# A change to a kernel

A Trainium2 kernel in Tile. Each change is traced through the code before it is run; then its result is given, and at the end why.

## The inputs

From the reference program:

~~~python
kernel_name = 'mk_perceiver_d2_seqx_r2_13f1aa'
~~~

The reference program's inputs, by name, type and shape:

~~~text
x: float32 [16, 64, 512]
ctx_1024: float32 [16, 1601, 512]
mask_Bx1xSxS2_bk1: bool [16, 1, 64, 1601]
L0_xattn_w_sim: float32 [1536]
L0_xattn_b_sim: float32 [1]
L0_xattn_W_qv: float32 [2048, 512]
L0_xattn_b_qv: float32 [512]
L0_attn_Wq: float32 [512, 512]
L0_attn_bq: float32 [512]
L0_attn_Wk: float32 [512, 512]
L0_attn_bk: float32 [512]
L0_attn_Wv: float32 [512, 512]
L0_attn_bv: float32 [512]
L0_attn_Wo: float32 [512, 512]
L0_attn_bo: float32 [512]
L0_ffn_router_w: float32 [512, 8]
L0_ffn_router_b: float32 [8]
L0_ffn_routed_w1: float32 [8, 512, 256]
L0_ffn_routed_w3: float32 [8, 512, 256]
L0_ffn_routed_w2: float32 [8, 256, 512]
L0_ffn_shared_w1: float32 [2, 512, 256]
L0_ffn_shared_w3: float32 [2, 512, 256]
L0_ffn_shared_w2: float32 [2, 256, 512]
L1_xattn_Wq: float32 [512, 512]
L1_xattn_bq: float32 [512]
L1_xattn_Wk: float32 [512, 512]
L1_xattn_bk: float32 [512]
L1_xattn_Wv: float32 [512, 512]
L1_xattn_bv: float32 [512]
L1_xattn_Wo: float32 [512, 512]
L1_xattn_bo: float32 [512]
L1_attn_Wq: float32 [512, 512]
L1_attn_Wk: float32 [512, 512]
L1_attn_Wv: float32 [512, 512]
L1_attn_lq1: float32 [16]
L1_attn_lq2: float32 [16]
L1_attn_lk1: float32 [16]
L1_attn_lk2: float32 [16]
L1_attn_Wo: float32 [512, 512]
L1_attn_bo: float32 [512]
L1_attn_ln1_g: float32 [512]
L1_attn_ln1_b: float32 [512]
L1_attn_ln2_g: float32 [512]
L1_attn_ln2_b: float32 [512]
L1_attn_W1: float32 [2048, 512]
L1_attn_b1: float32 [2048]
L1_attn_W2: float32 [512, 2048]
L1_attn_b2: float32 [512]
L1_ffn_w1: float32 [2048, 512]
L1_ffn_conv_w: float32 [2048, 1, 3]
L1_ffn_conv_b: float32 [2048]
L1_ffn_w2: float32 [512, 2048]
~~~

## The kernel

This version passes the check below. Parts that the changes do not touch are left out, as marked.

~~~python
import math
from contextlib import ExitStack
import concourse.bass as bass
import concourse.tile as tile
from concourse import mybir
from concourse.bass import ds, ts
from concourse.masks import make_identity
from concourse._compat import with_exitstack
F32 = mybir.dt.float32
U8 = mybir.dt.uint8
BF16 = mybir.dt.bfloat16
AF = mybir.ActivationFunctionType
ALU = mybir.AluOpType
AX = mybir.AxisListType
PSUM = bass.MemoryType.PSUM
P = 128
B, S, D, S2 = 16, 64, 512, 1601
NT = B * S // P
NH = 2
TH = NT // NH
NC = D // P
KT = [(k * P, min(P, S2 - k * P)) for k in range((S2 + P - 1) // P)]
KN = [(n * 512, min(512, S2 - n * 512)) for n in range((S2 + 511) // 512)]
NEXP, NSH, FFE = 8, 2, 256
FF = 2048
NF = FF // P
HX, HDX = 16, 32
HA, DA = 16, 16
LAMBDA_INIT = 0.8 - 0.6 * math.exp(-0.3)
# ... lines 30 to 32 left out
_COLS = {}
_n = 0
for _name, _w in (
    ("sim_w1", NC), ("sim_w2", NC), ("sim_w3", NC), ("a0_bq", NC), ("a0_bk", NC),
    ("x1_bq", NC), ("x1_bk", NC), ("x1_bv", NC), ("ln1_g", NC), ("ln1_b", NC),
    ("ln2_g", NC), ("ln2_b", NC), ("b1", NF), ("conv_b", NF), ("conv_w", 3 * NF),
):
    _COLS[_name] = (_n, _w)
    _n += _w
NCOLS = _n
_ROWS = {n: i for i, n in enumerate(("b_qv", "a0_bv", "a0_bo", "x1_bo", "a1_bo", "a1_b2"))}
# ... lines 44 to 51 stand in the diff
    r = pool.tile([P, D], F32, tag="row_" + name, name="row_" + name, bufs=1)
    i = _ROWS[name]
    g.nc.sync.dma_start(out=r, in_=g.rows[i : i + 1, :].to_broadcast([P, D]))
    return r
def col(g, name, i):
    at, n = _COLS[name]
    return g.cols[:, at + i : at + i + 1]
def mm(g, tag="mm"):
    return g.ps.tile([P, 512], F32, tag=tag, name="ps_" + tag, bufs=g.psbufs[tag])
def evac(g, out, in_):
    g.turn ^= 1
    if g.turn:
        g.nc.scalar.copy(out, in_)
    else:
        g.nc.vector.tensor_copy(out, in_)
# ... lines 67 to 74 left out
def ln_stats(g, pool, tiles):
    nc = g.nc
    n = len(tiles)
    mv = pool.tile([P, n, 2], F32, tag=f"ln_mv{n}", name="ln_mv")
    for i, t in enumerate(tiles):
        st = pool.tile([P, 6], F32, tag="ln_st", name="ln_st")
        nc.vector.bn_stats(st, t)
        nc.vector.bn_aggr(mv[:, i, :], st)
    return mv, rstd_of(g, pool, mv[:, :, 1], n)
def ln_apply(g, out, in_, stats, i):
    mv, r = stats
    g.nc.vector.tensor_scalar(
        out, in_, mv[:, i, 0:1], r[:, i : i + 1], ALU.subtract, ALU.mult
    )
def transpose4(g, src):
    pt = mm(g, tag="tp").rearrange("p (c x) -> p c x", c=NC)
    for c in range(NC):
        g.nc.tensor.transpose(pt[:, c, :], src[:, ts(c, P)], g.ident)
    return pt
def norm_half(g, small, upool, tpool, h, keep=False):
    stats = ln_stats(g, small, [g.x[t] for t in range(h * TH, (h + 1) * TH)])
    uT = tpool.tile([P, NC, 512], F32, tag="uT", name="uT")
    us = []
    for i in range(TH):
        u = upool.tile([P, D], F32, tag="u", name="u")
        ln_apply(g, u, g.x[h * TH + i], stats, i)
        evac(g, uT[:, :, ts(i, P)], transpose4(g, u))
        us.append(u)
    return us, uT
def mm_k(g, out, lhs, rhs, n=NC):
    for c in range(n):
        g.nc.tensor.matmul(out, lhsT=lhs(c), rhs=rhs(c), start=(c == 0), stop=(c == n - 1))
def softmax_rows(g, small, p):
    nc = g.nc
    negm = small.tile([P, 1], F32, tag="negm", name="negm")
    nc.vector.tensor_reduce(negm, p, AX.X, ALU.max, negate=True)
    rs = small.tile([P, 1], F32, tag="rs", name="rs")
    nc.scalar.activation(p, p, AF.Exp, bias=negm, accum_out=rs)
    nc.vector.reciprocal(rs, rs)
    return negm, rs
def load_ctx_T(g, pool, b, n):
    k0, w = KN[n]
    tag = "ctxT" if w == 512 else "ctxT_tail"
    t = pool.tile([P, NC, w], F32, tag=tag, name=tag, bufs=None if w == 512 else 2)
    g.nc.sync.dma_start(
        out=t, in_=g.ctx_T[b, :, k0 : k0 + w].rearrange("(c p) k -> p c k", p=P)
    )
    return t
def transpose_keys(g, pool, p):
    out = []
    for n, (k0, w) in enumerate(KN):
        pt = mm(g, tag="tp").rearrange("p (c x) -> p c x", c=4)
        pT = pool.tile([P, 4, P], F32, tag="pT", name="pT")
        blocks = (w + P - 1) // P
        for j in range(blocks):
            kw = min(P, w - j * P)
            g.nc.tensor.transpose(pt[:kw, j, :], p[:, k0 + j * P : k0 + j * P + kw], g.ident)
            out.append(pT[:kw, j, :])
        kw = min(P, w)
        evac(g, pT[:kw, :blocks, :], pt[:kw, :blocks, :])
    return out
def residual(g, small, t, ps, row):
    tmp = small.tile([P, D], F32, tag="res", name="res")
    g.nc.vector.tensor_tensor(tmp, ps, row, ALU.add)
    g.nc.gpsimd.tensor_tensor(g.x[t], g.x[t], tmp, ALU.add)
def l0_xattn(g, d):
    nc, tc = g.nc, g.tc
    with ExitStack() as es:
        pool = lambda n, k, **kw: es.enter_context(tc.tile_pool(name=n, bufs=k, **kw))
        one = pool("x0_one", 1)
# ... lines 145 to 151 stand in the diff
        spool = pool("x0_s", 1)
        brow = load_row(g, one, "b_qv")
        bsim = g.misc[:, 8:9]
        wqv = []
        same = one.tile([P, P], F32, tag="same", name="same")
        nc.gpsimd.memset(same, 0.0)
        nc.gpsimd.memset(same[0:S, 0:S], 1.0)
        nc.gpsimd.memset(same[S:P, S:P], 1.0)
# ... lines 160 to 166 stand in the diff
                    encW[:, c, :], encT[:, c, :], col(g, "sim_w3", c), col(g, "sim_w2", c),
                    ALU.mult, ALU.add,
                )
            hqT = tpool.tile([P, NC, 512], F32, tag="hqT", name="hqT", bufs=1)
            mcol = small.tile([P, TH], F32, tag="mcol", name="mcol")
            def similarity(i):
                t = h * TH + i
                p = ppool.tile([P, S2], F32, tag="p", name="p")
                for n, (k0, w) in enumerate(KN):
                    ps = mm(g)
                    cT = [load_ctx_T(g, kpool, 2 * t + j, n) for j in range(2)]
                    for c in range(NC):
                        for j in range(2):
                            nc.tensor.matmul(
                                ps[ts(j, S), :w],
                                lhsT=encW[:, c, ds(i * P + j * S, S)], rhs=cT[j][:, c, :],
# ... lines 183 to 191 left out
                negm, rs = softmax_rows(g, small, p)
# ... lines 193 to 196 left out
            def attended(i, p, rs):
                t = h * TH + i
                pT = transpose_keys(g, ptpool, p)
                po = mm(g, tag="acc")
                for n, (k0, w) in enumerate(KN):
                    kb = (w + P - 1) // P
                    kw = min(P, w)
# ... lines 204 to 252 left out
            for i in range(TH):
                t = h * TH + i
                eT, qT = encT[:, :, ts(i, P)], hqT[:, :, ts(i, P)]
# ... lines 256 to 265 left out
                nc.vector.tensor_tensor(f3, eT, pc, ALU.mult)
                po = mm(g, tag="acc")
                feats = (eT, qT, f2, f3)
                mm_k(
                    g, po,
                    lambda k: feats[k // NC][:, k % NC, :],
                    lambda k: wqv[k // NC][:, k % NC, :],
                    n=4 * NC,
                )
                residual(g, spool, t, po, brow)
def l0_attn(g, d):
    nc, tc = g.nc, g.tc
    with ExitStack() as es:
        pool = lambda n, k, **kw: es.enter_context(tc.tile_pool(name=n, bufs=k, **kw))
        one = pool("a0_one", 1)
        small = pool("a0_small", 4)
        upool = pool("a0_u", 3)
# ... lines 283 to 289 stand in the diff
        nc.gpsimd.affine_select(
            out=causal, in_=causal, compare_op=ALU.is_ge, fill=-1e30, base=0,
            pattern=[[-1, P]], channel_multiplier=1,
        )
        nc.gpsimd.memset(causal[S:P, 0:S], -1e30)
        for h in range(NH):
            _, uT = norm_half(g, small, upool, tpool, h)
            qT = tpool.tile([P, NC, 512], F32, tag="qT", name="qT")
            kT = tpool.tile([P, NC, 512], F32, tag="kT", name="kT")
            for f in range(NC):
                ps = mm(g)
                mm_k(g, ps, lambda c: wq[:, c, ts(f, P)], lambda c: uT[:, c, :])
                nc.vector.tensor_scalar(
                    qT[:, f, :], ps, col(g, "a0_bq", f), float(D) ** -0.5, ALU.add, ALU.mult
                )
                ps = mm(g)
                mm_k(g, ps, lambda c: wk[:, c, ts(f, P)], lambda c: uT[:, c, :])
                nc.scalar.activation(kT[:, f, :], ps, AF.Identity, bias=col(g, "a0_bk", f))
            vs = []
# ... lines 309 to 314 left out
            ps_, os_ = [], []
            for i in range(TH):
# ... lines 317 to 324 left out
                ps_.append((p, softmax_rows(g, small, p)[1]))
            for i, (p, rs) in enumerate(ps_):
                pt = mm(g, tag="tp")
                nc.tensor.transpose(pt[:, :P], p, g.ident)
                pT = spool.tile([P, P], F32, tag="pT", name="pT")
                nc.scalar.copy(pT, pt[:, :P])
                po = mm(g, tag="acc")
                nc.tensor.matmul(po, lhsT=pT, rhs=vs[i], start=True, stop=True)
                o = spool.tile([P, D], F32, tag="o", name="o", bufs=TH)
                nc.scalar.activation(o, po, AF.Copy, scale=rs)
                os_.append(o)
            for i, o in enumerate(os_):
                oT = spool.tile([P, NC, P], F32, tag="oT", name="oT")
                evac(g, oT, transpose4(g, o))
                py = mm(g, tag="acc")
                mm_k(g, py, lambda c: oT[:, c, :], lambda c: wo[:, c, :])
# ... lines 341 to 346 stand in the diff
        small = pool("f0_small", 2)
        upool = pool("f0_u", 3)
        tpool = pool("f0_t", 2)
        w2pool = pool("f0_w2", 4)
        spool = pool("f0_s", 3)
        rw = one.tile([P, NC, NEXP], F32, tag="rw", name="rw")
        nc.sync.dma_start(out=rw, in_=d["router_w"])
        before = one.tile([P, NEXP, NEXP], F32, tag="before", name="before")
        nc.gpsimd.memset(before, 0.0)
        for e in range(1, NEXP):
# ... lines 357 to 359 left out
        for h in range(NH):
            _, uT = norm_half(g, small, upool, tpool, h)
            uTs.append(uT)
            ps = mm(g, tag="tp")
            pl = ps[:, : TH * NEXP].rearrange("p (t e) -> p t e", t=TH)
# ... lines 365 to 392 left out
        for e in range(NEXP + NSH):
# ... lines 394 to 398 left out
            w2 = w2pool.tile([P, FFE // P, D], F32, tag="w2", name="w2")
            nc.sync.dma_start(out=w2, in_=d["e_w2"][e].rearrange("(c p) n -> p c n", p=P))
            for h in range(NH):
                hT = spool.tile([P, FFE // P, 512], F32, tag="hT", name="hT")
                for f in range(FFE // P):
                    ps1 = mm(g)
                    mm_k(g, ps1, lambda c: w13[:, 0, c, ts(f, P)], lambda c: uTs[h][:, c, :])
                    ps3 = mm(g)
                    mm_k(g, ps3, lambda c: w13[:, 1, c, ts(f, P)], lambda c: uTs[h][:, c, :])
                    si = spool.tile([P, 512], F32, tag="si", name="si")
                    nc.scalar.activation(si, ps1, AF.Silu)
                    nc.vector.tensor_tensor(hT[:, f, :], si, ps3, ALU.mult)
                for i in range(TH):
                    t = h * TH + i
                    po = mm(g, tag="acc")
                    mm_k(
                        g, po, lambda c: hT[:, c, ts(i, P)], lambda c: w2[:, c, :],
                        n=FFE // P,
                    )
                    if e < NEXP:
                        nc.vector.scalar_tensor_tensor(
                            g.x[t], po, gates[h][:, i, e : e + 1], g.x[t], ALU.mult, ALU.add
# ... lines 421 to 520 stand in the diff
        def finish(b, po, rs8):
            t, hb = divmod(b, 2)
            pt = mm(g, tag="tp")
            nc.tensor.transpose(pt[:NP, :P], rs8, g.ident)
            rsT = small.tile([NP, P], F32, tag="rsT", name="rsT")
            nc.vector.tensor_copy(rsT, pt[:NP, :P])
            pr = mm(g, tag="tp")
            for f in range(NC):
                for j in range(2):
                    nc.tensor.matmul(
# ... lines 531 to 540 stand in the diff
                rows = ts(r, HDX)
                nc.vector.tensor_tensor(
                    oT[rows, :, ts(hb, S)], pv[rows, :, r % 2, :], rb[rows], ALU.mult
# ... lines 544 to 673 stand in the diff
                att, att, m.unsqueeze(2).to_broadcast([P, 32, 32]), ALU.subtract
            )
            nc.scalar.activation(att, att, AF.Exp)
# ... lines 677 to 692 stand in the diff
            nc.vector.tensor_scalar(big, big, 1.0, None, ALU.max)
# ... lines 694 to 700 stand in the diff
            nc.vector.scalar_tensor_tensor(inv, inv, EPS, inv, ALU.mult, ALU.mult)
            nc.vector.scalar_tensor_tensor(r, r, 1.0 / 32, inv, ALU.mult, ALU.add)
            nc.vector.tensor_scalar(r, r, 1e-6, None, ALU.max)
            nc.scalar.activation(r, r, AF.Sqrt)
            nc.vector.reciprocal(r, r)
            nc.vector.scalar_tensor_tensor(
                big, big, 2.0**-64 * math.sqrt(32.0), r, ALU.mult, ALU.is_lt
# ... lines 708 to 764 stand in the diff
        pool = lambda n, k, **kw: es.enter_context(tc.tile_pool(name=n, bufs=k, **kw))
        one = pool("f1_one", 1)
        small = pool("f1_small", 4)
        upool = pool("f1_u", 3)
        tpool = pool("f1_t", 2)
        spool = pool("f1_s", 3)
        hpool = pool("f1_h", 1)
        def load(name, k):
            return load_unit(g, d[name][:, ts(k, 512)] if name == "w1T" else d[name][ts(k, 512), :])
        def ternary(name):
            ws = [load(name, k) for k in range(4)]
            part = small.tile([P, 4], F32, tag="wpart", name="wpart")
            for k, w in enumerate(ws):
                nc.vector.tensor_reduce(
                    part[:, k : k + 1], w, AX.XY, ALU.add, apply_absolute_value=True
                )
            ps = mm(g, tag="tp")
            nc.tensor.matmul(ps[:, :4], lhsT=g.ones, rhs=part, start=True, stop=True)
            inv = one.tile([P, 1], F32, tag="inv" + name, name="inv")
            nc.vector.tensor_reduce(inv, ps[:, :4], AX.X, ALU.add)
            nc.vector.tensor_scalar(inv, inv, 1.0 / (D * FF), EPS, ALU.mult, ALU.max)
            sc = one.tile([P, 1], F32, tag="sc" + name, name="sc")
            nc.vector.reciprocal(sc, inv)
            out = []
            for k, w in enumerate(ws):
                wb = one.tile([P, NC, 512], BF16, tag=f"b{name}{k}", name="wb")
                nc.vector.tensor_scalar(w, w, sc, 1.0, ALU.mult, ALU.min)
                nc.vector.tensor_scalar(w, w, -1.0, MAGIC, ALU.max, ALU.add)
# ... lines 793 to 812 left out
        w1, inv1 = ternary("w1T")
        w2, inv2 = ternary("w2T")
        for h in range(NH):
            stats = ln_stats(g, small, [g.x[h * TH + i] for i in range(TH)])
            uT = tpool.tile([P, NC, 512], BF16, tag="uT", name="uT")
            amax = small.tile([P, TH], F32, tag="amax1", name="amax1")
            us = []
# ... lines 820 to 841 left out
            for f in range(NF):
# ... lines 843 to 848 left out
                hs = spool.tile([P, nb, S], F32, tag="hs", name="hs")
# ... lines 850 to 876 left out
            qT = hpool.tile([P, NF, 512], BF16, tag="qT", name="qT")
            for f in range(NF):
                nc.gpsimd.tensor_tensor(sT[:, f, :], sT[:, f, :], scb, ALU.mult)
                nc.vector.tensor_scalar(qT[:, f, :], sT[:, f, :], MAGIC, MAGIC, ALU.add, ALU.subtract)
            for i in range(TH):
                t = h * TH + i
                po = mm(g, tag="acc")
                mm_k(
                    g, po, lambda f: qT[:, f, ts(i, P)],
                    lambda f: w2[f // 4][:, f % 4, :], n=NF,
                )
                o = spool.tile([P, D], F32, tag="out", name="o")
                nc.vector.scalar_tensor_tensor(
                    o, po, inv[:, i : i + 1], g.x[t], ALU.mult, ALU.add
                )
                nc.sync.dma_start(out=out[ts(t, P), :], in_=o)
def start(ctx, tc, d):
    nc = tc.nc
    g = Ctx()
# ... lines 896 to 902 stand in the diff
    for t in range(NT):
        xt = const.tile([P, D], F32, tag=f"x{t}", name="xt")
        nc.sync.dma_start(out=xt, in_=d["x"][ts(t, P), :])
        g.x.append(xt)
    g.ident = const.tile([P, P], F32, tag="ident", name="ident")
    make_identity(nc, g.ident)
    g.ones = const.tile([P, P], F32, tag="ones", name="ones")
    nc.gpsimd.memset(g.ones, 1.0)
    g.cols = const.tile([P, NCOLS], F32, tag="cols", name="cols")
    nc.sync.dma_start(out=g.cols, in_=d["cols"])
    g.misc = const.tile([P, NMISC], F32, tag="misc", name="misc")
    nc.sync.dma_start(out=g.misc, in_=d["misc"].to_broadcast([P, NMISC]))
    return g
@with_exitstack
def perceiver_kernel(ctx: ExitStack, tc: tile.TileContext, d: dict, out: bass.AP):
    g = start(ctx, tc, d)
# ... lines 919 to 926 stand in the diff
    def columns(v):
        return np.asarray(v).reshape(-1, P).T
    a = {}
    a["x"] = np.asarray(i["x"]).reshape(B * S, D)
    a["ctx"] = np.asarray(i["ctx_1024"])
    a["ctx_T"] = a["ctx"].transpose(0, 2, 1)
    a["mask"] = np.asarray(i["mask_Bx1xSxS2_bk1"]).reshape(B, S, S2)
    w_sim = np.asarray(i["L0_xattn_w_sim"])
    conv_w = np.asarray(i["L1_ffn_conv_w"]).reshape(NF, P, 3).transpose(1, 0, 2)
    parts = {
        "sim_w1": columns(w_sim[:D]), "sim_w2": columns(w_sim[D : 2 * D]),
        "sim_w3": columns(w_sim[2 * D :]),
        "a0_bq": columns(i["L0_attn_bq"]), "a0_bk": columns(i["L0_attn_bk"]),
        "x1_bq": columns(i["L1_xattn_bq"]), "x1_bk": columns(i["L1_xattn_bk"]),
        "x1_bv": columns(i["L1_xattn_bv"]),
        "ln1_g": columns(i["L1_attn_ln1_g"]), "ln1_b": columns(i["L1_attn_ln1_b"]),
# ... lines 943 to 993 left out
~~~

## The check

Each version is built for the chip and then run in the instruction-level simulator with its race detector on. The run must end, and the outputs must be finite and agree with the reference within bounds. A version can fail by a data race, a semaphore race, a deadlock, NaN or inf, wrong values, a read of memory that it has not written, or a refusal by the build. The simulator fills memory that was never written with NaN and refuses most reads of bytes that still belong to an earlier tile. Tile gives a tile its slot at its first write; tiles of one tag take their slots in the order in which the code first writes them, while other ready work may be reordered; a deadlock over slots is found when the kernel is built. The race detector takes semaphore waits and drains, with what follows from them, as order. Queue order serves between TensorE's matmuls and transposes, except in the row-tile case below; on another engine it does not order a compute instruction's write after an earlier compute instruction's read, whatever the distance. It also counts as data races, when nothing orders them, two engines on one PSUM bank and 32-partition quadrant, reads included; two matmuls from different row tiles of one tiling mode into one bank and quadrant; and two Pool instructions in which different Q7 cores both read or both write the same 16 partitions, the cores being counted from each operand's start partition. A wait on an engine's compute instruction covers its earlier compute instructions. Most reads of SBUF or PSUM bytes last written under another tensor's name are refused, padding included.

## Change 1, to the kernel above

~~~diff
--- before.py
+++ after.py
@@ -44,8 +44,8 @@
 NMISC = 8 + 1 + 4 * DA
 class Ctx:
     pass
-def load_unit(g, src):
-    w = g.wpool.tile([P, NC, 512], F32, tag="w", name="w")
+def load_unit(g, src, pool=None):
+    w = (pool or g.wpool).tile([P, NC, 512], F32, tag="w", name="w")
     g.nc.sync.dma_start(out=w, in_=src.rearrange("(c p) n -> p c n", p=P))
     return w
 def load_row(g, pool, name):
@@ -145,7 +145,7 @@
         small = pool("x0_small", 4)
         upool = pool("x0_u", TH + 2)
         tpool = pool("x0_t", 2)
-        kpool = pool("x0_k", 7)
+        kpool = pool("x0_k", 6)
         ppool = pool("x0_p", 2)
         ptpool = pool("x0_pt", 5)
         fpool = pool("x0_f", 2)
@@ -160,7 +160,7 @@
         for h in range(NH):
             enc, encT = norm_half(g, small, upool, tpool, h)
             if not wqv:
-                wqv = [load_unit(g, d["W_qv"][ts(k, 512), :]) for k in range(4)]
+                wqv = [load_unit(g, d["W_qv"][ts(k, 512), :], own) for k, own in enumerate((None,) * 3 + (one,))]
             encW = one.tile([P, NC, 512], F32, tag="encW", name="encW")
             for c in range(NC):
                 nc.vector.tensor_scalar(
@@ -283,7 +283,8 @@
         tpool = pool("a0_t", 2)
         vpool = pool("a0_v", TH + 2)
         spool = pool("a0_s", 3)
-        wq, wk, wv, wo = (load_unit(g, d["a0_W" + n]) for n in "qkvo")
+        wq, wk, wv = (load_unit(g, d["a0_W" + n]) for n in "qkv")
+        wo = load_unit(g, d["a0_Wo"], one)
         bv, bo = load_row(g, one, "a0_bv"), load_row(g, one, "a0_bo")
         causal = one.tile([P, P], F32, tag="causal", name="causal")
         nc.gpsimd.memset(causal, 0.0)
@@ -341,6 +342,8 @@
                 residual(g, spool, h * TH + i, py, bo)
 def l0_ffn(g, d):
     nc, tc = g.nc, g.tc
+    for w, n in ((g.wk, "k"), (g.wv, "v")):
+        nc.sync.dma_start(out=w, in_=d["x1_W" + n].rearrange("(c p) n -> p c n", p=P))
     with ExitStack() as es:
         pool = lambda n, k, **kw: es.enter_context(tc.tile_pool(name=n, bufs=k, **kw))
         one = pool("f0_one", 1)
@@ -421,100 +424,126 @@
                         )
                     else:
                         nc.vector.tensor_tensor(g.x[t], po, g.x[t], ALU.add)
-def l1_xattn(g, d):
+KC = [(0, 384), (384, 384), (768, 384), (1152, 449)]
+def l1_layer(g, d):
     nc, tc = g.nc, g.tc
-    wq, wk, wv, wo = (load_unit(g, d["x1_W" + n]) for n in "qkvo")
+    wk, wv = g.wk, g.wv
+    NP = HX // 2
     with ExitStack() as es:
         pool = lambda n, k, **kw: es.enter_context(tc.tile_pool(name=n, bufs=k, **kw))
-        one = pool("x1_one", 1)
-        small = pool("x1_small", 4)
-        bo = load_row(g, one, "x1_bo")
+        one = pool("l1_one", 1)
+        small = pool("l1_small", 2)
+        cpool = pool("x1_c", 3)
+        kpool = pool("x1_k", 6)
+        vpool = pool("x1_v", 16)
+        mpool = pool("x1_m", 1)
+        ppool = pool("x1_p", 4)
+        ptpool = pool("x1_pt", 5)
+        spool = pool("x1_s", 1)
+        apool = pool("a1_s", 1)
+        prod = pool("a1_prod", 2)
+        x1bo = load_row(g, one, "x1_bo")
+        a1bo, b2 = load_row(g, one, "a1_bo"), load_row(g, one, "a1_b2")
         parity = one.tile([P, 2], F32, tag="parity", name="parity")
         nc.gpsimd.memset(parity, 0.0)
         for r in range(4):
             nc.gpsimd.memset(parity[ts(r, HDX), r % 2 : r % 2 + 1], float(HDX) ** -0.5)
-        qTs = []
-        with tc.tile_pool(name="x1_u", bufs=2) as upool, tc.tile_pool(name="x1_t", bufs=1) as tpool:
-            for h in range(NH):
-                _, uT = norm_half(g, small, upool, tpool, h)
-                qT = one.tile([P, NC, 512], F32, tag=f"qT{h}", name="qT")
-                for f in range(NC):
-                    ps = mm(g)
-                    mm_k(g, ps, lambda c: wq[:, c, ts(f, P)], lambda c: uT[:, c, :])
-                    nc.scalar.activation(qT[:, f, :], ps, AF.Identity, bias=col(g, "x1_bq", f))
-                qTs.append(qT)
-        cpool = pool("x1_c", 3)
-        kpool = pool("x1_k", 4)
-        vpool = pool("x1_v", 13)
-        mpool = pool("x1_m", 2)
-        ppool = pool("x1_p", 4)
-        ptpool = pool("x1_pt", 8)
-        spool = pool("x1_s", 2)
-        ctxs, kTs = {}, {}
+        spread = one.tile([NP, 2, NC, P], F32, tag="spread", name="spread")
+        nc.gpsimd.memset(spread, 0.0)
+        for j in range(2):
+            for pl in range(2):
+                nc.gpsimd.memset(spread[:, j, :, ds((2 * pl + j) * HDX, HDX)], 1.0)
+            nc.gpsimd.affine_select(
+                out=spread[:, j], in_=spread[:, j], compare_op=ALU.is_equal, fill=0.0,
+                base=0, pattern=[[-2, NC], [-1, 2], [0, 2 * HDX]], channel_multiplier=1,
+            )
+        lam = one.tile([P, 2], F32, tag="lam", name="lam")
+        lq = g.misc[:, 9 : 9 + 4 * DA].rearrange("p (k q d) -> p k q d", k=2, q=2)
+        lprod = one.tile([P, 2, DA], F32, tag="lprod", name="lprod")
+        nc.vector.tensor_tensor(lprod, lq[:, :, 0, :], lq[:, :, 1, :], ALU.mult)
+        nc.vector.tensor_reduce(lam, lprod, AX.X, ALU.add)
+        nc.scalar.activation(lam, lam, AF.Exp)
+        nc.vector.scalar_tensor_tensor(
+            lam[:, 0:1], lam[:, 0:1], LAMBDA_INIT, lam[:, 1:2], ALU.add, ALU.subtract
+        )
+        zero = one.tile([P, 1], F32, tag="zero", name="zero")
+        nc.gpsimd.memset(zero, 0.0)
+        ctxs, kTs, vs = {}, {}, {}
         def load_ctx(b):
-            ctxs[b] = [load_ctx_T(g, cpool, b, n) for n in range(len(KN))]
+            for n, (k0, w) in enumerate(KC):
+                tag = "ctxT" if n < 3 else "ctxT_last"
+                t = cpool.tile([P, NC, w], F32, tag=tag, name=tag, bufs=None if n < 3 else 1)
+                nc.sync.dma_start(
+                    out=t, in_=g.ctx_T[b, :, k0 : k0 + w].rearrange("(c p) k -> p c k", p=P)
+                )
+                ctxs[b, n] = t
         def project_k(b, f, n):
-            if (b, f) not in kTs:
-                kTs[b, f] = kpool.tile([P, S2], F32, tag="kT", name="kT")
-            k0, w = KN[n]
+            w = KC[n][1]
             ps = mm(g)
-            mm_k(g, ps[:, :w], lambda c: wk[:, c, ts(f, P)], lambda c: ctxs[b][n][:, c, :])
-            nc.scalar.activation(
-                kTs[b, f][:, k0 : k0 + w], ps[:, :w], AF.Identity, bias=col(g, "x1_bk", f)
-            )
-        def project_v(b):
-            vs = []
-            for k, (k0, kw) in enumerate(KT):
+            mm_k(g, ps[:, :w], lambda c: wk[:, c, ts(f, P)], lambda c: ctxs[b, n][:, c, :])
+            tag = "kT" if n < 3 else "kT_last"
+            kT = kpool.tile([P, w], F32, tag=tag, name=tag, bufs=None if n < 3 else 2)
+            nc.scalar.activation(kT, ps[:, :w], AF.Identity, bias=col(g, "x1_bk", f))
+            kTs[b, f, n] = kT
+        def project_v(b, half, n):
+            k0, w = KC[n]
+            for k in range((w + P - 1) // P):
+                kw = min(P, w - k * P)
                 ps = mm(g)
                 mm_k(
-                    g, ps[:kw, :],
-                    lambda c: ctxs[b][k // 4][:, c, ds((k % 4) * P, kw)],
-                    lambda c: wv[:, c, :],
-                )
-                v = vpool.tile([P, D], F32, tag="v", name="v")
-                evac(g, v[:kw], ps[:kw, :])
-                vs.append(v)
-            return vs
-        def prepare(b):
+                    g, ps[:kw, :256],
+                    lambda c: ctxs[b, n][:, c, ds(k * P, kw)],
+                    lambda c: wv[:, c, ts(half, 256)],
+                )
+                v = vpool.tile([P, 256], F32, tag="v", name="v")
+                evac(g, v[:kw], ps[:kw, :256])
+                vs[b, half, k0 // P + k] = v[:kw]
+        def queries(t):
+            u = apool.tile([P, D], F32, tag="z", name="u")
+            ln_apply(g, u, g.x[t], ln_stats(g, small, [g.x[t]]), 0)
+            uT = apool.tile([P, NC, P], F32, tag="hT", name="uT", bufs=2)
+            evac(g, uT, transpose4(g, u))
+            wq = load_unit(g, d["x1_Wq"])
+            ps = mm(g).rearrange("p (f x) -> p f x", f=NC)
+            for f in range(NC):
+                mm_k(g, ps[:, f, :], lambda c: wq[:, c, ts(f, P)], lambda c: uT[:, c, :])
+            qT = spool.tile([P, NC, P], F32, tag="qT", name="qT", bufs=2)
+            at, n = _COLS["x1_bq"]
+            nc.vector.tensor_tensor(
+                qT, ps, g.cols[:, at : at + n].unsqueeze(2).to_broadcast([P, NC, P]), ALU.add
+            )
+            return qT
+        def prepare(b, qT):
             mk = mpool.tile([P, S2], U8, tag="mk", name="mk")
             for j in range(2):
                 nc.sync.dma_start(out=mk[ts(j, S), :], in_=g.mask[b])
             nc.vector.tensor_scalar(mk, mk, 0.0, None, ALU.is_equal)
-            qbd = spool.tile([P, NC, 2, S], F32, tag="qbd", name="qbd")
-            h, i = divmod(b, B // NH)
+            qbd = spool.tile([P, NC, 2, S], F32, tag="qbd", name="qbd", bufs=2)
             for j in range(2):
                 nc.vector.tensor_scalar(
-                    qbd[:, :, j, :], qTs[h][:, :, ts(i, S)], parity[:, j : j + 1], None, ALU.mult
+                    qbd[:, :, j, :], qT[:, :, ts(b % 2, S)], parity[:, j : j + 1], None, ALU.mult
                 )
             return mk, qbd
-        def scores(b, f, mk, qbd, between):
-            ps_ = []
-            for j in range(2):
-                p = ppool.tile([P, S2], F32, tag="p", name="p")
-                nc.gpsimd.memset(p, -1e15)
-                ps_.append(p)
-            for n, (k0, w) in enumerate(KN):
-                banks = [mm(g), mm(g)]
-                for j in range(2):
-                    nc.tensor.matmul(
-                        banks[j][:, :w],
-                        lhsT=qbd[ts(j, 2 * HDX), f].rearrange("p j s -> p (j s)"),
-                        rhs=kTs[b, f][ts(j, 2 * HDX), k0 : k0 + w],
-                        start=True, stop=True,
-                    )
-                for j in range(2):
-                    nc.vector.copy_predicated(
-                        ps_[j][:, k0 : k0 + w], mk[:, k0 : k0 + w], banks[j][:, :w]
-                    )
-                between(n)
-            return ps_
-        def attend(b, f, ps_, vs, po, rs8):
-            pTs = [transpose_keys(g, ptpool, p) for p in ps_]
-            for k, (k0, kw) in enumerate(KT):
+        def scores(b, f, ns, ps_, mk, qbd):
+            banks = [(n, j, mm(g)) for n in ns for j in range(2)]
+            for n, j, bank in banks:
+                nc.tensor.matmul(
+                    bank[:, : KC[n][1]],
+                    lhsT=qbd[ts(j, 2 * HDX), f].rearrange("p j s -> p (j s)"),
+                    rhs=kTs[b, f, n][ts(j, 2 * HDX), :],
+                    start=True, stop=True,
+                )
+            for n, j, bank in banks:
+                k0, w = KC[n]
+                nc.vector.copy_predicated(
+                    ps_[j][:, k0 : k0 + w], mk[:, k0 : k0 + w], bank[:, :w]
+                )
+        def attend(b, f, pTs, po):
+            for k in range(len(KT)):
                 for j in range(2):
                     nc.tensor.matmul(
                         po[ts(j, 2 * HDX), ts(f, P)],
-                        lhsT=vs[k][:kw, ts(2 * f + j, 2 * HDX)], rhs=pTs[j][k],
+                        lhsT=vs[b, f // 2, k][:, ts(2 * (f % 2) + j, 2 * HDX)], rhs=pTs[j][k],
                         start=(k == 0), stop=(k == len(KT) - 1),
                     )
         otile = {}
@@ -531,10 +560,10 @@
                         pr[:, ts(f, S)], lhsT=spread[:, j, f, :], rhs=rsT[:, ts(j, S)],
                         start=(j == 0), stop=(j == 1),
                     )
-            rb = spool.tile([P, NC, S], F32, tag="rb", name="rb", bufs=1)
+            rb = spool.tile([P, NC, S], F32, tag="rb", name="rb")
             nc.scalar.copy(rb.rearrange("p f s -> p (f s)"), pr[:, : NC * S])
             if hb == 0:
-                otile[t] = spool.tile([P, NC, P], F32, tag="oT", name="oT", bufs=1)
+                otile[t] = spool.tile([P, NC, P], F32, tag="oT", name="oT")
             oT = otile[t]
             pv = po.rearrange("p (f j s) -> p f j s", f=NC, j=2)
             for r in range(4):
@@ -544,130 +573,60 @@
                 )
             if hb == 0:
                 return
+            wo = load_unit(g, d["x1_Wo"])
             at, n = _COLS["x1_bv"]
             nc.vector.tensor_tensor(
                 oT, oT, g.cols[:, at : at + n].unsqueeze(2).to_broadcast([P, NC, P]), ALU.add
             )
             py = mm(g, tag="acc")
             mm_k(g, py, lambda c: oT[:, c, :], lambda c: wo[:, c, :])
-            residual(g, spool, t, py, bo)
+            residual(g, spool, t, py, x1bo)
             otile.pop(t)
-        NP = HX // 2
-        spread = one.tile([NP, 2, NC, P], F32, tag="spread", name="spread")
-        nc.gpsimd.memset(spread, 0.0)
-        for j in range(2):
-            for pl in range(2):
-                nc.gpsimd.memset(spread[:, j, :, ds((2 * pl + j) * HDX, HDX)], 1.0)
-            nc.gpsimd.affine_select(
-                out=spread[:, j], in_=spread[:, j], compare_op=ALU.is_equal, fill=0.0,
-                base=0, pattern=[[-2, NC], [-1, 2], [0, 2 * HDX]], channel_multiplier=1,
-            )
-        AHEAD = 3
-        load_ctx(0)
-        for f in range(AHEAD):
-            for n in range(len(KN)):
-                project_k(0, f, n)
-        pending = None
-        vs = None
-        for b in range(B):
-            mk, qbd = prepare(b)
-            po = rs8 = None
-            for f in range(NC):
-                bk, fk = divmod(b * NC + f + AHEAD, NC)
-                ps_ = scores(
-                    b, f, mk, qbd, lambda n: project_k(bk, fk, n) if bk < B else None
-                )
-                if pending is not None:
-                    attend(*pending)
-                if f == 0:
-                    if pending is not None:
-                        finish(b - 1, *pending[-2:])
-                    vs = project_v(b)
-                    po = mm(g, tag="acc")
-                    rs8 = small.tile([P, NP], F32, tag="rs8", name="rs8")
-                    if b + 1 < B:
-                        load_ctx(b + 1)
-                for j, p in enumerate(ps_):
-                    rs = softmax_rows(g, small, p)[1]
-                    nc.vector.tensor_copy(rs8[:, 2 * f + j : 2 * f + j + 1], rs)
-                pending = (b, f, ps_, vs, po, rs8)
-        attend(*pending)
-        finish(B - 1, *pending[-2:])
-def l1_attn(g, d):
-    nc, tc = g.nc, g.tc
-    QT = 2
-    wq, wk, wv, wo = (load_unit(g, d["a1_W" + n]) for n in "qkvo")
-    with ExitStack() as es:
-        pool = lambda n, k, **kw: es.enter_context(tc.tile_pool(name=n, bufs=k, **kw))
-        one = pool("a1_one", 1)
-        small = pool("a1_small", 4)
-        upool = pool("a1_u", 4)
-        spool = pool("a1_s", 2)
-        qpool = pool("a1_q", 2)
-        prod = pool("a1_prod", 4)
-        hpool = pool("a1_h", 1)
-        w1, w2 = [], []
-        for k in range(4):
-            w = one.tile([P, NC, 512], F32, tag=f"w1_{k}", name="w1")
-            nc.sync.dma_start(out=w, in_=d["W1T"][:, ts(k, 512)].rearrange("(c p) n -> p c n", p=P))
-            w1.append(w)
-        for k in range(4):
-            w = one.tile([P, NC, 512], F32, tag=f"w2_{k}", name="w2")
-            nc.sync.dma_start(out=w, in_=d["W2T"][ts(k, 512), :].rearrange("(c p) n -> p c n", p=P))
-            w2.append(w)
-        bo, b2 = load_row(g, one, "a1_bo"), load_row(g, one, "a1_b2")
-        lam = one.tile([P, 2], F32, tag="lam", name="lam")
-        lq = g.misc[:, 9 : 9 + 4 * DA].rearrange("p (k q d) -> p k q d", k=2, q=2)
-        lprod = one.tile([P, 2, DA], F32, tag="lprod", name="lprod")
-        nc.vector.tensor_tensor(lprod, lq[:, :, 0, :], lq[:, :, 1, :], ALU.mult)
-        nc.vector.tensor_reduce(lam, lprod, AX.X, ALU.add)
-        nc.scalar.activation(lam, lam, AF.Exp)
-        nc.vector.scalar_tensor_tensor(
-            lam[:, 0:1], lam[:, 0:1], LAMBDA_INIT, lam[:, 1:2], ALU.add, ALU.subtract
-        )
         CH = 2
-        def products(q, k, out, split):
+        def products(q, k, out, n, split):
             kv = k.rearrange("p (j d) -> p j d", d=16).unsqueeze(1).to_broadcast([P, CH, 32, 16])
-            n = q.shape[1] // 16 // CH
-            for i in range(n):
+            for i in range(n // CH):
                 pr = prod.tile([P, CH, 32, 16], F32, tag="prod", name="prod")
-                qv = q[:, ts(i, CH * 16)].rearrange("p (i d) -> p i d", d=16)
+                qv = q[:, ts(i, CH), :]
                 eng = nc.gpsimd if i % split == split - 1 else nc.vector
                 eng.tensor_tensor(pr, qv.unsqueeze(2).to_broadcast([P, CH, 32, 16]), kv, ALU.mult)
                 nc.vector.tensor_reduce(
                     out[:, ts(i, CH * 32)], pr.rearrange("p i j d -> p (i j) d"), AX.X, ALU.add
                 )
-        def norm_T(src, stats, i, gname, bname, dst):
-            z = spool.tile([P, D], F32, tag="z", name="z")
-            ln_apply(g, z, src, stats, i)
+                if i % 4 == 3:
+                    yield
+        def norm_T(src, gname, bname):
+            z = apool.tile([P, D], F32, tag="z", name="z")
+            ln_apply(g, z, src, ln_stats(g, small, [src]), 0)
             pt = transpose4(g, z)
+            dst = apool.tile([P, NC, P], F32, tag="hT", name="hT", bufs=2)
             for c in range(NC):
                 nc.scalar.activation(
                     dst[:, c, :], pt[:, c, :], AF.Identity,
                     scale=col(g, gname, c), bias=col(g, bname, c),
                 )
-        def project(t):
-            u = upool.tile([P, D], F32, tag="u", name="u")
+            return dst
+        def later(t):
+            u = apool.tile([P, D], F32, tag="u", name="u")
             ln_apply(g, u, g.x[t], ln_stats(g, small, [g.x[t]]), 0)
-            hT = spool.tile([P, NC, P], F32, tag="hT", name="hT")
-            norm_T(u, ln_stats(g, small, [u]), 0, "ln1_g", "ln1_b", hT)
+            hT = norm_T(u, "ln1_g", "ln1_b")
             qkv = []
-            for w, s in ((wq, float(DA) ** -0.5), (wk, 1.0), (wv, 1.0)):
+            for n, s in (("q", float(DA) ** -0.5), ("k", 1.0), ("v", 1.0)):
+                w = load_unit(g, d["a1_W" + n])
                 ps = mm(g)
                 mm_k(g, ps, lambda c: hT[:, c, :], lambda c: w[:, c, :])
-                o = qpool.tile([P, D], F32, tag=f"qkv{len(qkv)}", name="qkv")
+                o = apool.tile([P, D], F32, tag="qkv" + n, name="qkv")
                 nc.scalar.activation(o, ps, AF.Copy, scale=s)
                 qkv.append(o)
-            return u, qkv
-        def attention(q, k, v):
-            raw = spool.tile([P, 32 * 32], F32, tag="raw", name="raw", bufs=1)
-            products(q, k, raw, 3)
-            isnum = spool.tile([P, 32 * 32], U8, tag="isnum", name="isnum", bufs=1)
-            nc.vector.tensor_tensor(isnum, raw, raw, ALU.is_equal)
+            q, k, v = qkv
+            yield
+            att = apool.tile([P, 32, 32], F32, tag="att", name="att")
+            raw = att.rearrange("p i j -> p (i j)")
+            yield from products(q.rearrange("p (i d) -> p i d", d=16), k, raw, 32, 3)
+            nan = apool.tile([P, 32 * 32], U8, tag="nan", name="nan")
+            nc.vector.tensor_tensor(nan, raw, raw, ALU.not_equal)
             nc.vector.tensor_scalar(raw, raw, FMAX, -FMAX, ALU.min, ALU.max)
-            att = spool.tile([P, 32, 32], F32, tag="att", name="att", bufs=1)
-            nc.gpsimd.memset(att, 0.0)
-            nc.vector.copy_predicated(att.rearrange("p i j -> p (i j)"), isnum, raw)
+            nc.vector.copy_predicated(raw, nan, zero.to_broadcast([P, 32 * 32]))
             m = small.tile([P, 32], F32, tag="am", name="am")
             nc.vector.tensor_reduce(m, att, AX.X, ALU.max)
             nc.vector.tensor_tensor(
@@ -677,16 +636,17 @@
             nc.vector.tensor_reduce(m, att, AX.X, ALU.add)
             nc.vector.reciprocal(m, m)
             nc.vector.tensor_scalar(m[:, HA:], m[:, HA:], lam[:, 0:1], None, ALU.mult)
-            a2 = spool.tile([P, 2, HA, HA], F32, tag="a2", name="a2", bufs=1)
             for c in range(2):
                 hs = slice(c * HA, (c + 1) * HA)
                 nc.gpsimd.tensor_tensor(
-                    a2[:, c], att[:, hs, hs], m[:, hs].unsqueeze(2).to_broadcast([P, HA, HA]),
-                    ALU.mult,
-                )
-            nc.vector.tensor_tensor(a2[:, 0], a2[:, 0], a2[:, 1], ALU.subtract)
-            o = spool.tile([P, D], F32, tag="o", name="o")
-            products(a2[:, 0].rearrange("p a h -> p (a h)"), v, o, 2)
+                    att[:, hs, hs], att[:, hs, hs],
+                    m[:, hs].unsqueeze(2).to_broadcast([P, HA, HA]), ALU.mult,
+                )
+            a2 = att[:, :HA, :HA]
+            nc.vector.tensor_tensor(a2, a2, att[:, HA:, HA:], ALU.subtract)
+            yield
+            o = apool.tile([P, D], F32, tag="qkvq", name="o")
+            yield from products(a2, v, o, HA, 2)
             o3 = o.rearrange("p (a d) -> p a d", a=HA)
             big = small.tile([P, HA], F32, tag="big", name="big")
             nc.vector.tensor_reduce(big, o3, AX.X, ALU.max, apply_absolute_value=True)
@@ -694,7 +654,7 @@
             inv = small.tile([P, HA], F32, tag="inv", name="inv")
             nc.vector.reciprocal(inv, big)
             nc.vector.tensor_tensor(o3, o3, inv.unsqueeze(2).to_broadcast([P, HA, 32]), ALU.mult)
-            sq = spool.tile([P, D], F32, tag="z", name="sq")
+            sq = apool.tile([P, D], F32, tag="z", name="sq")
             nc.scalar.activation(sq, o, AF.Square)
             r = small.tile([P, HA], F32, tag="rms", name="rms")
             nc.vector.tensor_reduce(r, sq.rearrange("p (a d) -> p a d", a=HA), AX.X, ALU.add)
@@ -708,57 +668,90 @@
             )
             nc.vector.scalar_tensor_tensor(r, r, 1.0 - LAMBDA_INIT, big, ALU.mult, ALU.mult)
             nc.vector.tensor_tensor(o3, o3, r.unsqueeze(2).to_broadcast([P, HA, 32]), ALU.mult)
-            return o
-        def connect(u, o):
-            oT = spool.tile([P, NC, P], F32, tag="hT", name="oT")
+            oT = apool.tile([P, NC, P], F32, tag="hT", name="oT", bufs=2)
             evac(g, oT, transpose4(g, o))
-            py = mm(g, tag="acc")
+            wo = load_unit(g, d["a1_Wo"])
+            py = mm(g)
             mm_k(g, py, lambda c: oT[:, c, :], lambda c: wo[:, c, :])
-            nc.vector.tensor_tensor(o, py, bo, ALU.add)
+            nc.vector.tensor_tensor(o, py, a1bo, ALU.add)
             nc.gpsimd.tensor_tensor(u, u, o, ALU.add)
-        def feed_forward(tiles, us):
-            stats = ln_stats(g, small, us)
-            h2T = hpool.tile([P, NC, QT * P], F32, tag="h2T", name="h2T")
-            for i in range(QT):
-                norm_T(us[i], stats, i, "ln2_g", "ln2_b", h2T[:, :, ts(i, P)])
-            hid = hpool.tile([P, NF, QT * P], F32, tag="hid", name="hid")
-            for f in range(NF):
-                ps = mm(g)
-                mm_k(
-                    g, ps[:, : QT * P],
-                    lambda c: w1[f // 4][:, c, ts(f % 4, P)],
-                    lambda c: h2T[:, c, :],
-                )
-                nc.scalar.activation(hid[:, f, :], ps[:, : QT * P], AF.Relu, bias=col(g, "b1", f))
-            sums = []
-            for i, t in enumerate(tiles):
-                nc.gpsimd.tensor_tensor(us[i], us[i], b2, ALU.add)
-                nc.gpsimd.tensor_tensor(g.x[t], g.x[t], us[i], ALU.add)
-                po = mm(g, tag="acc")
-                mm_k(
-                    g, po, lambda f: hid[:, f, ts(i, P)],
-                    lambda f: w2[f // 4][:, f % 4, :], n=NF,
-                )
-                sums.append((g.x[t], po))
-            return sums
-        def add(sums):
-            for x, po in sums:
-                nc.vector.tensor_tensor(x, po, x, ALU.add)
-        sums, us = [], []
-        ahead = project(0)
-        for t in range(NT):
-            u, qkv = ahead
-            if t + 1 < NT:
-                ahead = project(t + 1)
-            o = attention(*qkv)
-            add(sums)
-            sums = []
-            connect(u, o)
-            us.append(u)
-            if len(us) == QT:
-                sums = feed_forward(range(t + 1 - QT, t + 1), us)
-                us = []
-        add(sums)
+            yield
+            h2T = norm_T(u, "ln2_g", "ln2_b")
+            nc.gpsimd.tensor_tensor(u, u, b2, ALU.add)
+            nc.gpsimd.tensor_tensor(g.x[t], g.x[t], u, ALU.add)
+            po = mm(g, tag="acc")
+            for k in range(4):
+                w = load_unit(g, d["W1T"][:, ts(k, 512)])
+                ps = mm(g).rearrange("p (f x) -> p f x", f=4)
+                hid = apool.tile([P, 4, P], F32, tag="hid", name="hid", bufs=2)
+                for f in range(4):
+                    mm_k(g, ps[:, f, :], lambda c: w[:, c, ts(f, P)], lambda c: h2T[:, c, :])
+                    nc.scalar.activation(
+                        hid[:, f, :], ps[:, f, :], AF.Relu, bias=col(g, "b1", 4 * k + f)
+                    )
+                w = load_unit(g, d["W2T"][ts(k, 512), :])
+                for f in range(4):
+                    nc.tensor.matmul(
+                        po, lhsT=hid[:, f, :], rhs=w[:, f, :],
+                        start=(k + f == 0), stop=(k + f == 6),
+                    )
+                if k == 1:
+                    yield
+            nc.vector.tensor_tensor(g.x[t], po, g.x[t], ALU.add)
+        load_ctx(0)
+        qT = queries(0)
+        for n in range(len(KC)):
+            project_k(0, 0, n)
+        pending = None
+        behind = iter(())
+        for b in range(B):
+            if b % 2 == 0 and b > 0:
+                qT = qT_next
+            mk, qbd = prepare(b, qT)
+            for f in range(NC):
+                bk, fk = divmod(b * NC + f + 1, NC)
+                ahead = (lambda n: project_k(bk, fk, n)) if bk < B else (lambda n: None)
+                ps_ = []
+                for j in range(2):
+                    p = ppool.tile([P, S2], F32, tag="p", name="p")
+                    nc.gpsimd.memset(p, -1e15)
+                    ps_.append(p)
+                scores(b, f, (0, 1), ps_, mk, qbd)
+                pTs = []
+                if pending is not None:
+                    pTs.append(transpose_keys(g, ptpool, pending[2][0]))
+                scores(b, f, (2, 3), ps_, mk, qbd)
+                rs = [softmax_rows(g, small, p)[1] for p in ps_]
+                if pending is not None:
+                    pTs.append(transpose_keys(g, ptpool, pending[2][1]))
+                    attend(*pending[:2], pTs, pending[3])
+                    if f == 0:
+                        finish(b - 1, *pending[3:])
+                if f == 0:
+                    po = mm(g, tag="acc")
+                    rs8 = small.tile([P, NP], F32, tag="rs8", name="rs8")
+                for j in range(2):
+                    nc.vector.tensor_copy(rs8[:, 2 * f + j : 2 * f + j + 1], rs[j])
+                for n in range(len(KC)):
+                    ahead(n)
+                    if f % 2 == 0:
+                        project_v(b, f // 2, n)
+                if f == 2 and b + 1 < B:
+                    load_ctx(b + 1)
+                if b % 2 == 1 and f == 1 and b + 1 < B:
+                    qT_next = queries(b // 2 + 1)
+                pending = (b, f, ps_, po, rs8)
+                if b % 2 == 0 and b > 0 and f == 0:
+                    behind = later(b // 2 - 1)
+                for _ in range(2):
+                    next(behind, None)
+            for _ in behind if b % 2 == 1 else ():
+                pass
+        pTs = [transpose_keys(g, ptpool, p) for p in pending[2]]
+        attend(*pending[:2], pTs, pending[3])
+        finish(B - 1, *pending[3:])
+        for _ in later(NT - 1):
+            pass
 def l1_ffn(g, d, out):
     nc, tc = g.nc, g.tc
     with ExitStack() as es:
@@ -896,7 +889,8 @@
     g.nc, g.tc, g.turn = nc, tc, 0
     g.ctx, g.ctx_T, g.mask, g.rows = d["ctx"], d["ctx_T"], d["mask"], d["rows"]
     const = ctx.enter_context(tc.tile_pool(name="const", bufs=1))
-    g.wpool = ctx.enter_context(tc.tile_pool(name="weights", bufs=4))
+    g.wpool = ctx.enter_context(tc.tile_pool(name="weights", bufs=3))
+    g.wk, g.wv = (const.tile([P, NC, 512], F32, tag="x1w" + n, name="x1w") for n in "kv")
     g.ps = ctx.enter_context(tc.tile_pool(name="psum", bufs=2, space=PSUM))
     g.psbufs = {"mm": 4, "tp": 2, "acc": 2}
     g.x = []
@@ -919,8 +913,7 @@
     l0_xattn(g, d)
     l0_attn(g, d)
     l0_ffn(g, d)
-    l1_xattn(g, d)
-    l1_attn(g, d)
+    l1_layer(g, d)
     l1_ffn(g, d, out)
 def layout(i):
     import numpy as np
~~~

### Trace

**Step 1. Hunks.**
- `load_unit` gains `pool=None`. Tag `w`, [P, 4, 512] F32, 8 KiB.
- `x0_k` goes from 7 to 6. The fourth `wqv` unit goes to `one`.
- l0_attn: `wo` goes to `one`, and `wq, wk, wv` stay in `g.wpool`.
- l0_ffn: DMAs fill `g.wk` and `g.wv`.
- l1_xattn and l1_attn merge into `l1_layer`: `KC` chunks, kT per chunk, v in halves, and generator `later`. Tags: ctxT, kT, v, pT, p, z, hT, att, nan, hid; PSUM mm, tp, acc.
- `finish`: bufs changes, `wo` loaded on use, `x1bo`.
- `start`: `weights` pool goes from 4 to 3, plus two const tiles, `x1wk` and `x1wv`.
- The entry calls `l1_layer`. `l1_ffn` has no hunk.

**Step 2. Does l1_layer fit?** Usable bytes per partition are about 208 KiB, as the Trainium skill's SBUF page gives it.
- const: 16384 + 512·3 + 320 + 16384 = 34624. weights: 24576. Sum 59200.
- `l1_one`: 6144 + 4096 + 128 + about 96 = 10464, giving 69664.
- `l1_small`: about 2112, giving 71776.
- `x1_c`: 18432 + 7200, giving 97408. `x1_k`: 9216 + 3648, giving 110272. `x1_v`: 16384, giving 126656. `x1_m`: 1632, giving 128288.
- `x1_p`: 4·6432, giving 154016. `x1_pt`: 10240, giving 164256. `x1_s`: 4096 + 4096 + 1024 + 2048 + 2048, giving 177568.
- `a1_s`: 2048 + 4096 + 2048 + 6144 + 4096 + 1024 + 4096, giving 201120. `a1_prod`: 8192, giving 209312.

About 3.5 KiB remains. The x0 total depends on left-out tiles and cannot be formed.

**Step 3. Slots of kT, v and ctxT.** `project_k(0, 0, n)` writes three kT and one kT_last. Trip f=0 writes the next three, making 6 of 6 and 2 of 2. At f=1 the first set has been read by `scores(b, 0, ...)`. For v, `project_v(b, 0)` writes 13 of 16. Their readers are the attends of f=0 and f=1, issued in trips 1 and 2, before `project_v(b, 1)` at f=2. `load_ctx(b + 1)` comes at f=2, after `ahead(n)` (f=3 of b) and `project_v(b, 1, n)`, the last readers of ctxs[b]. Trip f=3 then projects (b+1, 0) from the new context. These counts agree.

**Step 4. Do 8 pT tiles in 5 slots lock?** Two `transpose_keys` calls write A0..A3, B0..B3. With A0..A3 and B0 written, `attend` can run k=0..3 on A0 and B0, which frees two slots for B1 and B2. Then k=4..7 frees A1 and B1, and B3 follows. Those matmuls are ready work, and only order within the tag is fixed. No cycle follows from these lines.

**Step 5. Do three acc tiles ever need to be live?** `po` of b is first written in trip f=1. `finish(b - 1)` in trip f=0 reads the old po and, for odd b-1, writes `py`: two tiles. The po of `later` lives across `if k == 1: yield`, but the two `next(behind, None)` calls per trip exhaust it before the even trip whose `finish` makes a py. Alongside it there is only one main po. Two slots serve.

**Step 6. Accumulation flags.** `start=(k + f == 0)` holds only at (0,0), and `stop=(k + f == 6)` only at (3,3). `ps[:, f, :]` runs four complete groups in turn in one bank. A later `start` clears bits and not data, by the Trainium skill's PSUM page, so finished columns stand. In `scores` the two row tiles go to different banks, and four banks fit mm's 4.

**Step 7. Single-slot tags in `a1_s`.** `o` takes tag `qkvq`, whose q is last read by the first `products`, already exhausted by `yield from`. z is read by its transposes or reduction before the next z. hT has two slots: h2T held over the yield and one for the `queries` uT. `u` is held to the add `nc.gpsimd.tensor_tensor(g.x[t], g.x[t], u, ALU.add)`, and the next `later` starts after exhaustion. `zero`, `lam` and `spread` are written before use. `g.wk` and `g.wv` are filled by the l0_ffn DMAs under their own names. `g.x[t]` in `later(b // 2 - 1)` follows the residual in `finish(b - 1)`. No fault here.

**Step 8. Who else needs four slots of `g.wpool`?** In l0_xattn four units are held, but only three are in `g.wpool`. The same holds in l0_attn. In `l1_layer` each weight is consumed soon after its load. The w13 lines of l0_ffn are left out. In `l1_ffn`, `load` calls `load_unit(g, ...)` with no pool, so `g.wpool`, now `bufs=3`. Then:

`ws = [load(name, k) for k in range(4)]`

By hand for `ternary("w1T")`: loads k=0,1,2 take the three slots (older weights from `l1_layer` have drained). Load k=3 first-writes a fourth tile of tag `w` and needs the release of one of w0..w2.

Can w0 be released? Its first reader is `tensor_reduce(part[:, k : k + 1], w, ...)`, but its later accessor is `nc.vector.tensor_scalar(w, w, sc, 1.0, ALU.mult, ALU.min)`. A release waits for all accessors. `sc` is `reciprocal(sc, inv)`, `inv` reduces `ps[:, :4]`, and that is the matmul with `rhs=part`, all four columns. Column 3 is the reduce of w3, which needs the load k=3. The cycle is: load w3 → release of w0 → scale of w0 → sc → part[:, 3] → load w3. The same holds for w1 and w2.

**Step 9. Can reordering or a hidden line break it?** Every edge of the cycle is a data dependency or the slot bound, so no schedule avoids it. Lines 793 to 812 come after the quoted accesses and can only lengthen lifetimes. The old pool had exactly 4 slots, which this function needed.

**Step 10. Weighing.** The space sum of the new layer closes, and the new layer's slot reuse shows no cycle. The certain fault is the four units held at once in `l1_ffn` against three `weights` slots, a slot deadlock to be found when the kernel is built. A space refusal in x0, whose tiles are partly unseen, is only possible and ranks below it. The forecast is a deadlock.

Verdict before the run: it deadlocks (chance of passing: 3 in 100).

### Result

The version deadlocked.

~~~text
DeadlockException: Deadlock detected!
Tile q_19382 (needed by I-19383, InstTensorScalarPtr from kernel.py::824) is waiting for a slot of tag 'q' (without tag= or offset=, a tile's tag is its name) of pool 'f1_u' (bufs=3); all of that tag's slots are held by q_19355, q_19364, q_19373.
Tile w_19250 (needed by I-19251, InstDMACopy from kernel.py::49) is waiting for a slot of tag 'w' (without tag= or offset=, a tile's tag is its name) of pool 'weights' (bufs=3); all of that tag's slots are held by w_19244, w_19246, w_19248.
If the tiles on a line above must be live at the same time, raise bufs= for their tag or give some of them another tag.
  line 983, in kernel: with tile.TileContext(nc) as tc:
~~~

## Trying a fix

Step 8 found this fault. The second message line is its cycle: tag 'w' of pool 'weights' (bufs=3) is full with w_19244, w_19246 and w_19248, so w_19250 cannot be loaded. The q_19382 line, tag 'q' of 'f1_u', likely only follows: later transposes queue behind the blocked tp tile of `ternary`.

~~~diff
--- before.py
+++ after.py
@@ -764,5 +764,9 @@
         hpool = pool("f1_h", 1)
         def load(name, k):
-            return load_unit(g, d[name][:, ts(k, 512)] if name == "w1T" else d[name][ts(k, 512), :])
+            src = d[name][:, ts(k, 512)] if name == "w1T" else d[name][ts(k, 512), :]
+            if k < 3:
+                return load_unit(g, src)
+            nc.sync.dma_start(out=g.wk, in_=src.rearrange("(c p) n -> p c n", p=P))
+            return g.wk
         def ternary(name):
             ws = [load(name, k) for k in range(4)]
~~~

Three units take the three slots and the fourth lands in `g.wk`, a const tile of the same shape that is dead after `l1_layer`, so all four can be live and no byte is added. Its rewrite for `w2T` waits for the last use by `w1T`, which needs nothing later. The 'q' line should vanish, since `f1_u` is as it was in the passing kernel. The risk left is a fault hidden elsewhere: the space totals of x0, a0 and f1, or a race in `l1_layer`. Chance of passing: 80 in 100.

The patched version passed the check.

The pass confirms the cycle and its cure: three units in `weights` and the fourth in `g.wk` can all be live. It also settles the space doubts for x0, a0 and f1. The likely reading of the 'q' line rests on left-out lines; the pass agrees with it. The patch adds no bytes and keeps the change, but ties the fourth load to the earlier uses of `g.wk`. The patched version was not run on a chip.

## Why change 1 failed

The rule that decides the case is from the settled behaviour of Tile and the code: a slot frees only after the tile's last accessor, and here that accessor needs a value computed from all four units. Before the change, `g.wpool` had `bufs=4`, exactly what `ws = [load(name, k) for k in range(4)]` holds at once, and that protected these lines.

On a chip. The build stops while the instructions are being ordered, so no program exists and nothing reaches a chip.

The trace in hindsight. The forecast of a deadlock was right, and step 8 decided it. Steps 3, 4 and 5 hold: the patched version leaves the slots of `l1_layer` as they were and is built and run.

Step 2 recounts to about 209,250 of about 212,800 bytes, about 3,600 left. The trace did not foresee the 'q' wait. Step 10's doubt about x0 space is settled by the run, because the patch leaves the x0 pools untouched and the patched version passes.

To carry over. When a change lowers `bufs` of a pool shared across functions, count in every user, untouched ones included, how many tiles of the tag must be live before the first can be released. A scale that is computed from all of them and then applied to each keeps them all live.
